# A change to a kernel

A Trainium2 kernel in raw Bass. Each change is traced through the code before it is run; then its result is given, and at the end why.

## The inputs

From the reference program:

~~~python
kernel_name = 'mk_vit_tower_postln_d4_tok_img768_r4_12778d'
~~~

The reference program's inputs, by name, type and shape:

~~~text
x: float32 [16, 3, 128, 128]
L0_tok_W: float32 [192, 768]
L0_attn_Wqkv: float32 [576, 192]
L0_attn_Wproj: float32 [192, 192]
L0_attn_Wv: float32 [16, 256]
L0_attn_bv: float32 [16]
L0_ffn_ln1_w: float32 [192]
L0_ffn_ln1_b: float32 [192]
L0_ffn_ln2_w: float32 [192]
L0_ffn_ln2_b: float32 [192]
L0_ffn_attn_qkv_w: float32 [192, 576]
L0_ffn_attn_qkv_b: float32 [576]
L0_ffn_attn_proj_w: float32 [192, 192]
L0_ffn_attn_proj_b: float32 [192]
L0_ffn_w_g: float32 [192, 8]
L0_ffn_exp_fc_w: float32 [8, 192, 768]
L0_ffn_exp_fc_b: float32 [8, 1, 768]
L0_ffn_exp_proj_w: float32 [8, 768, 192]
L0_ffn_exp_proj_b: float32 [8, 1, 192]
L1_attn_Wq: float32 [192, 192]
L1_attn_bq: float32 [192]
L1_attn_Wk: float32 [192, 192]
L1_attn_bk: float32 [192]
L1_attn_Wv: float32 [192, 192]
L1_attn_bv: float32 [192]
L1_attn_Wo: float32 [192, 192]
L1_attn_bo: float32 [192]
L1_ffn_gate_w: float32 [192, 16]
L1_ffn_gate_b: float32 [16]
L1_ffn_fc1_w: float32 [16, 192, 384]
L1_ffn_fc1_b: float32 [16, 384]
L1_ffn_ln_w: float32 [16, 384]
L1_ffn_ln_b: float32 [16, 384]
L1_ffn_fc2_w: float32 [16, 384, 192]
L1_ffn_fc2_b: float32 [16, 192]
L2_attn_Wqkv: float32 [192, 576]
L2_attn_bqkv: float32 [576]
L2_attn_Wb1: float32 [192, 128]
L2_attn_Wb2: float32 [128, 60]
L2_attn_temperature: float32 [1]
L2_attn_Wproj: float32 [192, 192]
L2_attn_bproj: float32 [192]
L2_attn_ln_w: float32 [192]
L2_attn_ln_b: float32 [192]
L2_attn_mn_w: float32 [16]
L2_attn_mn_b: float32 [16]
L2_ffn_gate_w: float32 [8, 192]
L2_ffn_w13: float32 [8, 1024, 192]
L2_ffn_w2: float32 [8, 192, 512]
L2_ffn_norm_w: float32 [8, 192]
L3_attn_qkv_w: float32 [3, 192, 192]
L3_attn_c_proj_w: float32 [192, 192]
L3_ffn_weight_t: int8 [192, 192]
L3_ffn_bias: float32 [192]
~~~

## The kernel

This version passes the check below. Parts that the changes do not touch are left out, as marked.

~~~python
import math
from contextlib import ExitStack
import numpy as np
import concourse.bass as bass
from concourse import mybir
P = 128
IMAGES, PATCHES = 16, 64
TOKENS = IMAGES * PATCHES
TILES = TOKENS // P
C = 192
KH = C // 2
HEADS, HD = 12, 16
BLOCKS = 3
PAIRS = HEADS // 2
PATCH_IN = 768
KT_PATCH = PATCH_IN // P
BANK = 512
LN_EPS = 1e-5
# ... lines 19 to 48 left out
CAPACITY = TOKENS * 2 * 5 // (4 * 8)
SLOTS = 8 * CAPACITY
ROW_TILES = ((0, P), (P, P), (2 * P, CAPACITY - 2 * P))
CHOICES = 3
# ... lines 53 to 82 left out
def allocate(nc, ctx):
    k = Core()
    k.nc = nc
    def sb(name, shape, dt=F32):
        return ctx.enter_context(nc.sbuf_tensor(name, shape, dt))
    k.S = Signals(nc, ctx)
    k.const = sb("const", [P, CONST_WIDTH])
    k.small = sb("small", [KH + 1, 2, SMALL_WIDTH])
    k.wattn = sb("wattn", [KH + 1, 2, 4 * C])
    k.h = sb("h", [P, TILES, C])
    k.x1 = sb("x1", [P, TILES, C])
    k.ht = sb("ht", [KH + 1, 2, TOKENS])
    k.xs = [sb(f"xs{u}", [P, C]) for u in (0, 1)]
    k.ys = [sb(f"ys{u}", [P, C]) for u in (0, 1)]
    k.ln = {}
    for tag in ("in_", "out_"):
# ... lines 99 to 104 left out
    k.minus_half = sb("minus_half", [P, 2 * HEADS])
    k.ps = ctx.enter_context(nc.psum_tensor("ps", [P, 8, BANK], F32))
    return k
def bank(k, b):
    return k.ps[:, b, :]
def banks(k, b, n):
    return k.ps[:, b:b + n, :].rearrange("p b c -> p (b c)")
def load_constants(nc, k, io):
    S = k.S
    with nc.Block() as block:
# ... lines 115 to 120 left out
        def _(pool):
            nc.gpsimd.memset(k.minus_half[:, :], -0.5)
# ... lines 123 to 126 left out
def embed(nc, k, io):
    S = k.S
    with ExitStack() as own:
        xt = own.enter_context(nc.sbuf_tensor("patches_t", [P, KT_PATCH, TOKENS], F32))
# ... lines 131 to 133 left out
        def _(sp):
            sp.dma_start(w[:, :, :], io["w_embed"]).then_inc(S["w_embed_loaded"], 16)
            for kt in range(0, KT_PATCH, 2):
                sp.dma_start(xt[:, kt, :], io["patches_t"][kt]).then_inc(S[f"patches_loaded{kt}"], 16)
        @block.scalar
        def _(act):
            for kt in range(1, KT_PATCH, 2):
                act.dma_start(xt[:, kt, :], io["patches_t"][kt]).then_inc(S[f"patches_loaded{kt}"], 16)
        @block.tensor
        def _(pe):
            pe.wait_ge(S["w_embed_loaded"], 16)
            for kt in range(KT_PATCH):
                pe.wait_ge(S[f"patches_loaded{kt}"], 16)
                for t in range(TILES):
                    last = nc.tensor.matmul(bank(k, t)[:, 0:C], xt[:, kt, t * P:(t + 1) * P], w[:, kt, :],
                                            start=(kt == 0), stop=(kt == KT_PATCH - 1))
# ... lines 150 to 154 left out
def ln_stats(nc, k, dve, row, tile, tag, eps=LN_EPS):
    S, b = k.S, k.ln[tag]
    nc.vector.bn_stats(b.stats[:, :], row).then_inc(S[tag + "stats_ready"], 1)
    dve.wait_ge(S[tag + "stats_ready"], tile + (S.at(tag + "stats_ready") + 1))
    nc.vector.memset(b.pause[:, :], 0.0)
    nc.vector.bn_aggr(b.meanvar[:, :], b.stats[:, :]).then_inc(S[tag + "meanvar_ready"], 1)
    dve.wait_ge(S[tag + "meanvar_ready"], tile + (S.at(tag + "meanvar_ready") + 1))
    nc.vector.tensor_scalar_add(b.vareps[:, :], b.meanvar[:, 1:2], eps).then_inc(S[tag + "vareps_ready"], 1)
def ln_power(nc, k, pool, tile, tag):
    S, b = k.S, k.ln[tag]
    pool.wait_ge(S[tag + "vareps_ready"], tile + (S.at(tag + "vareps_ready") + 1))
    nc.gpsimd.tensor_tensor(b.rstd[:, :], b.vareps[:, :], k.minus_half[:, 0:1], ALU.pow).then_inc(S[tag + "rstd_ready"], 1)
def ln_apply(nc, k, dve, dst, src, tile, tag):
    S, b = k.S, k.ln[tag]
    dve.wait_ge(S[tag + "rstd_ready"], tile + (S.at(tag + "rstd_ready") + 1))
    return nc.vector.tensor_scalar(dst, src, b.meanvar[:, 0:1], b.rstd[:, :], ALU.subtract, ALU.mult)
LN_SIGNALS = ("stats_ready", "meanvar_ready", "vareps_ready", "rstd_ready")
def tile_of(t, tile):
    return t[:, bass.ds(tile, 1), :].rearrange("p a c -> p (a c)")
def allocate_attention(nc, k, ctx, tag):
    def two(name, shape):
        return [ctx.enter_context(nc.sbuf_tensor(f"{tag}{name}{u}", shape, F32)) for u in (0, 1)]
    a = Core()
    a.xt = two("xt", [KH + 1, 2, P])
    a.qkv = two("qkv", [P, 3, C])
    a.wide = two("wide", [P, 3, HEADS, 2, HD])
    a.qt = two("qt", [P, BLOCKS, P])
    a.kt = two("kt", [P, BLOCKS, 4, PATCHES])
    a.vd = two("vd", [P, PAIRS, 2, 2, HD])
    a.sc = two("sc", [P, HEADS, PATCHES])
    a.pr = two("pr", [P, HEADS, PATCHES])
    a.prt = two("prt", [P, PAIRS, P])
# ... lines 187 to 191 left out
    a.os = two("os", [P, HEADS, HD])
    a.ot = two("ot", [KH + 1, 2, P])
    a.t24 = two("t24", [P, 2 * HEADS])
    a.r24 = two("r24", [P, 2 * HEADS])
    a.tmp = two("tmp", [P, 2, HEADS, HD])
    a.tmp2 = two("tmp2", [P, 2, HEADS, HD])
# ... lines 198 to 201 left out
def clear_attention(nc, k, slots=False):
    a, S = k.a, k.S
    with nc.Block() as block:
# ... lines 205 to 215 left out
        def _(dve):
            for u in (0, 1):
                nc.vector.memset(a.kt[u][:, :, :, :], 0.0)
                nc.vector.memset(a.vd[u][:, :, :, :, :], 0.0)
# ... lines 220 to 232 stand in the diff
    raw = kind == "softmax"
    two = (0, 1)
    score_read = "p_ready" if kind == "linear" else "masked"
    weights_ready = "p_ready" if kind in ("linear", "segments") else "exped"
    scores = banks(k, 3, 2)[:, 0:HEADS * PATCHES]
    turned_p = banks(k, 5, 2)[:, 0:PAIRS * P]
    with ExitStack() as own:
        if kind == "segments":
            bil_w = own.enter_context(nc.sbuf_tensor("bil_w", [KH, PAIRS, 256], F32))
            kft = [own.enter_context(nc.sbuf_tensor(f"kft{u}", [KH, 2, P], F32)) for u in two]
            prod = [own.enter_context(nc.sbuf_tensor(f"prod{u}", [P, HEADS, HD, HD], F32)) for u in two]
        block = own.enter_context(nc.Block())
        def n(name, tile, each=1, more=0):
            return tile * each + (S.at(name) + more + 1)
        @block.sync
        def _(sp):
            sp.dma_start(k.wattn[:, :, :], io["wattn"][layer]).then_inc(S["wattn_loaded"], 16)
            if ahead is not None:
                ahead(sp)
            if kind == "segments":
                sp.dma_start(bil_w[:, :, :], io["bil_w"]).then_inc(S["bil_w_loaded"], 16)
        @block.tensor
        def _(pe):
            pe.wait_ge(S["wattn_loaded"], S.at("wattn_loaded") + 16)
# ... lines 257 to 273 stand in the diff
                        last = nc.tensor.transpose(bank(k, 0)[0:KH, f * P:(f + 1) * P],
                                                   k.xs[u][:, f * KH:(f + 1) * KH], ident)
                    last.then_inc(S["x_turned"], 1)
                if in_c:
                    tile = s - 2
                    pe.wait_ge(S[weights_ready], n(weights_ready, tile))
                    if not (isinstance(tile, int) and tile == 0):
                        pe.wait_ge(S["y_ready"], n("y_ready", tile - 1))
                    for p in range(PAIRS):
# ... lines 283 to 288 stand in the diff
                        pe.wait_ge(S["vd_ready"], n("vd_ready", s - 1))
                    for c in range(3):
                        for f in two:
                            out = banks(k, 1, 2)[:, c * 256:c * 256 + C]
                            last = nc.tensor.matmul(out, a.xt[u][0:KH + f, f, :],
                                                    k.wattn[0:KH + f, f, c * C:(c + 1) * C],
                                                    start=(f == 0), stop=(f == 1))
                    last.then_inc(S["qkv_projected"], 1)
                if in_c:
                    pe.wait_ge(S["prt_ready"], n("prt_ready", s - 2))
                    for p in range(PAIRS):
                        last = nc.tensor.matmul(bank(k, 7)[:, p * 64:(p + 1) * 64], a.prt[u][:, p, :],
# ... lines 301 to 312 stand in the diff
                            pe.wait_ge(S["bil_used"], n("bil_used", s, 6, c - 3))
# ... lines 314 to 326 stand in the diff
                    for m in range(BLOCKS):
                        nc.tensor.transpose(bank(k, 0)[:, m * P:(m + 1) * P],
                                            wide[:, 0, m * P:(m + 1) * P], ident)
                    for m in range(BLOCKS):
                        nc.tensor.matmul(bank(k, 1)[:, m * PATCHES:(m + 1) * PATCHES],
                                         wide[:, 1, m * P:(m + 1) * P], const(k, "fold64"),
# ... lines 333 to 348 stand in the diff
                        for f in two:
                            last = nc.scalar.activation(a.xt[u][0:KH, f, :], bank(k, 0)[0:KH, f * P:(f + 1) * P],
                                                        ACT.Identity, scale=small(k, pre_ln + "_w")[0:KH, f, :],
                                                        bias=small(k, pre_ln + "_b")[0:KH, f, :])
                    else:
                        last = nc.scalar.activation(a.xt[u][0:KH, :, :].rearrange("p f t -> p (f t)"),
                                                    bank(k, 0)[0:KH, 0:2 * P], ACT.Copy)
                    last.then_inc(S["xt_ready"], 1)
                if in_c:
                    act.wait_ge(S["p_turned"], n("p_turned", s - 2))
                    nc.scalar.activation(a.prt[u][:, :, :].rearrange("p a t -> p (a t)"), turned_p,
                                         ACT.Copy).then_inc(S["prt_ready"], 1)
                if in_a:
                    act.wait_ge(S["qkv_projected"], n("qkv_projected", s))
                    src = k.ps[:, 1:3, :].rearrange("p b (c x) -> p (b c) x", c=2)
                    if raw:
                        for b in two:
                            r = slice(64 * b, 64 * b + 64)
                            last = nc.scalar.activation(a.wide[u][r, :, :, b, :],
                                                        src[r, 0:3, 0:C].rearrange("p c (h d) -> p c h d", d=HD), ACT.Copy)
                        last.then_inc(S["wide_ready"], 1)
                    else:
                        nc.scalar.activation(a.qkv[u][:, :, :], src[:, 0:3, 0:C], ACT.Copy).then_inc(S["qkv_ready"], 1)
                    if kind == "segments":
                        act.wait_ge(S["k_turned"], n("k_turned", s))
                        nc.scalar.activation(kft[u][:, :, :].rearrange("p f t -> p (f t)"), bank(k, 0)[0:KH, 0:2 * P],
                                             ACT.Copy).then_inc(S["kft_ready"], 1)
                    if kind == "linear":
                        act.wait_ge(S["clipped"], n("clipped", s))
                        nc.scalar.activation(a.tmp2[u][:, :, :, :], a.tmp[u][:, :, :, :], ACT.Exp).then_inc(S["elu_exp"], 1)
                if in_b and kind != "linear":
# ... lines 380 to 421 stand in the diff
            heads = [P, HEADS, HD]
            score = scores.rearrange("p (h t) -> p h t", t=PATCHES)
            def input_rows(s, u):
                if pre_ln:
                    ln_stats(nc, k, dve, tile_of(k.h, s), s, "in_")
                    ln_apply(nc, k, dve, k.xs[u][:, :], tile_of(k.h, s), s, "in_").then_inc(S["x_ready"], 1)
                else:
                    nc.vector.tensor_copy(k.xs[u][:, :], tile_of(k.h, s)).then_inc(S["x_ready"], 1)
            def bilinear_values(s, u):
                dve.wait_ge(S["qkv_ready"], n("qkv_ready", s))
                for c in range(6):
                    dve.wait_ge(S["bil_ready"], n("bil_ready", s, 6, c))
                    v0 = a.qkv[u][:, 2, 32 * c:32 * c + 32].rearrange("p (h d) -> p h d", h=2)
                    nc.vector.tensor_tensor(
                        prod[u][:, 2 * c:2 * c + 2, :, :], bank(k, c % 3).rearrange("p (h e j) -> p h e j", h=2, e=HD),
                        bcast(v0.unsqueeze(2), [P, 2, HD, HD]), ALU.mult).then_inc(S["bil_used"], 1)
                dve.wait_ge(S["bil_used"], n("bil_used", s, 6, 5))
                nc.vector.tensor_reduce(a.tmp[u][:, 0, :, :].rearrange("p h e -> p (h e)"),
                                        prod[u][:, :, :, :].rearrange("p h e j -> p (h e) j"),
                                        AX.X, ALU.add).then_inc(S["v_summed"], 1)
                dve.wait_ge(S["v_summed"], n("v_summed", s))
                for b in two:
                    r = slice(64 * b, 64 * b + 64)
                    nc.vector.tensor_tensor(a.wide[u][r, 2, :, b, :], a.tmp[u][r, 0, :, :],
                                            bcast(const(k, "bv")[r, :].unsqueeze(1), [64, HEADS, HD]), ALU.add)
                    last = nc.vector.tensor_copy(a.wide[u][r, 0:2, :, b, :],
                                                 a.qkv[u][r, 0:2, :].rearrange("p c (h d) -> p c h d", d=HD))
                last.then_inc(S["wide_ready"], 1)
            def positive_keys(s, u):
                dve.wait_ge(S["qkv_ready"], n("qkv_ready", s))
                nc.vector.tensor_scalar_min(a.tmp[u][:, :, :, :].rearrange("p c h d -> p (c h d)"),
                                            a.qkv[u][:, 0:2, :].rearrange("p c x -> p (c x)"), 0.0).then_inc(S["clipped"], 1)
                g = tile_of(a.gate1, s)
                for b in two:
# ... lines 456 to 461 stand in the diff
                    for c in two:
                        last = nc.vector.scalar_tensor_tensor(
                            out=a.wide[u][r, c, :, b, :], in0=a.qkv[u][r, c, :].rearrange("p (h d) -> p h d", d=HD),
                            scalar=0.0, in1=a.tmp2[u][r, c, :, :], op0=ALU.max, op1=ALU.add)
                last.then_inc(S["wide_ready"], 1)
            def rotated_keys(s, u):
# ... lines 468 to 474 stand in the diff
                dve.wait_ge(S["square_sums"], n("square_sums", s))
                nc.vector.tensor_scalar(a.t24[u][:, :], a.r24[u][:, :], 1.0 / HD, 1.1920928955078125e-07,
                                        ALU.mult, ALU.add).then_inc(S["ms_ready"], 1)
# ... lines 478 to 483 stand in the diff
                dve.wait_ge(S["normed"], n("normed", s))
                half = [P, 2 * HEADS, HD // 2]
# ... lines 486 to 489 left out
                x4 = a.tmp[u][:, :, :, :].rearrange("p c h (s d) -> p (c h s) d", s=2)
# ... lines 491 to 493 left out
                for b in two:
                    r = slice(64 * b, 64 * b + 64)
                    last = nc.vector.tensor_tensor(a.wide[u][r, 0:2, :, b, :], a.tmp[u][r, :, :, :], a.tmp2[u][r, :, :, :], ALU.add)
                last.then_inc(S["wide_ready"], 1)
            def masked_maximum(s, u):
                dve.wait_ge(S["scored"], n("scored", s))
                if kind in ("softmax", "rotary"):
# ... lines 501 to 504 left out
                if kind == "linear":
                    nc.vector.tensor_tensor(a.pr[u][:, :, :], score, bcast(const(k, "causal01").unsqueeze(1), every),
                                            ALU.mult).then_inc(S["p_ready"], 1)
                if kind == "segments":
# ... lines 509 to 526 left out
            def weights(s, u):
                if kind in ("softmax", "rotary"):
                    dve.wait_ge(S["exped"], n("exped", s))
                    nc.vector.tensor_reduce(a.sum[u][:, :], a.pr[u][:, :, :], AX.X, ALU.add).then_inc(S["sum_ready"], 1)
                    dve.wait_ge(S["sum_ready"], n("sum_ready", s))
                    nc.vector.reciprocal(a.rsum[u][:, :], a.sum[u][:, :]).then_inc(S["rsum_ready"], 1)
                if kind == "linear":
                    dve.wait_ge(S["p_ready"], n("p_ready", s))
                    nc.vector.tensor_reduce(a.sum[u][:, :], a.pr[u][:, :, :], AX.X, ALU.add).then_inc(S["sum_ready"], 1)
                    dve.wait_ge(S["sum_ready"], n("sum_ready", s))
                    nc.vector.tensor_scalar_add(a.max[u][:, :], a.sum[u][:, :], 1e-6).then_inc(S["max_ready"], 1)
                    dve.wait_ge(S["max_ready"], n("max_ready", s))
                    nc.vector.reciprocal(a.rsum[u][:, :], a.max[u][:, :]).then_inc(S["rsum_ready"], 1)
                if kind == "segments":
                    dve.wait_ge(S["exped"], n("exped", s))
                    w4 = a.seg[u][:, :, 0:4].rearrange("p h (s t) -> p h s t", t=2)
                    nc.vector.tensor_tensor(w4, a.segp[u][:, :, 0:4].rearrange("p h (s t) -> p h s t", t=2),
                                            bcast(a.segp[u][:, :, 4:6].unsqueeze(3), [P, HEADS, 2, 2]), ALU.add).then_inc(S["w32"], 1)
                    nc.vector.tensor_tensor(a.sc[u][:, :, :], bcast(const(k, "tail01").unsqueeze(1), every),
                                            bcast(a.segp[u][:, :, 7:8], every), ALU.mult).then_inc(S["tail_ready"], 1)
                    dve.wait_ge(S["w32"], n("w32", s))
                    nc.vector.tensor_tensor(a.seg[u][:, :, 0:4], a.seg[u][:, :, 0:4],
                                            bcast(a.segp[u][:, :, 6:7], [P, HEADS, 4]), ALU.add).then_inc(S["w64"], 1)
                    nc.vector.tensor_reduce(a.sum[u][:, :], a.segp[u][:, :, :], AX.X, ALU.add).then_inc(S["sum_ready"], 1)
                    dve.wait_ge(S["w64"], n("w64", s))
                    dve.wait_ge(S["tail_ready"], n("tail_ready", s))
                    nc.vector.tensor_tensor(a.pr[u][:, :, :].rearrange("p h (s t) -> p h s t", t=SEG),
                                            a.sc[u][:, :, :].rearrange("p h (s t) -> p h s t", t=SEG),
                                            bcast(a.seg[u][:, :, 0:4].unsqueeze(3), [P, HEADS, 4, SEG]),
                                            ALU.add).then_inc(S["p_ready"], 1)
                    dve.wait_ge(S["sum_ready"], n("sum_ready", s))
                    nc.vector.reciprocal(a.rsum[u][:, :], a.sum[u][:, :]).then_inc(S["rsum_ready"], 1)
            def normalised(s, u):
                dve.wait_ge(S["rsum_ready"], n("rsum_ready", s))
                dve.wait_ge(S["mixed"], n("mixed", s))
                o = bank(k, 7)[:, 0:2 * C].rearrange("p (h b d) -> p h b d", b=2, d=HD)
                for b in two:
                    r = slice(64 * b, 64 * b + 64)
                    last = nc.vector.tensor_tensor(a.os[u][r, :, :], o[r, :, b, :],
                                                   bcast(a.rsum[u][r, :].unsqueeze(2), [64, HEADS, HD]), ALU.mult)
                last.then_inc(S["o_scaled" if kind == "linear" else "os_ready"], 1)
                if kind == "linear":
                    dve.wait_ge(S["o_scaled"], n("o_scaled", s))
                    nc.vector.tensor_reduce(a.hs[u][:, :], a.os[u][:, :, :], AX.X, ALU.add).then_inc(S["hsum"], 1)
                    dve.wait_ge(S["hsum"], n("hsum", s))
                    nc.vector.scalar_tensor_tensor(out=a.os[u][:, :, :], in0=a.os[u][:, :, :], scalar=float(HD),
# ... lines 573 to 575 left out
                    nc.vector.tensor_tensor(a.hsq[u][:, :, :], a.os[u][:, :, :], a.os[u][:, :, :],
                                            ALU.mult).then_inc(S["hsquared"], 1)
                    dve.wait_ge(S["hsquared"], n("hsquared", s))
                    nc.vector.tensor_reduce(a.hs[u][:, :], a.hsq[u][:, :, :], AX.X, ALU.add).then_inc(S["hsqsum"], 1)
# ... lines 580 to 585 stand in the diff
                    dve.wait_ge(S["hnormed"], n("hnormed", s))
                    nc.vector.tensor_tensor(a.os[u][:, :, :], a.os[u][:, :, :],
                                            bcast(const(k, "mn_w").unsqueeze(1), heads), ALU.mult).then_inc(S["hweighted"], 1)
# ... lines 589 to 628 stand in the diff
            "projected", "y_ready", "rsum_ready", "sum_ready", "max_ready"]
    both += ["in_" + x for x in LN_SIGNALS if pre_ln] + ["out_" + x for x in LN_SIGNALS if not keep]
    if kind != "softmax":
        both.append("qkv_ready")
    both += ["p_ready"] if kind == "linear" else ["centred", "exped", "masked"]
    if kind == "segments":
        both.append("p_ready")
    S.passed(wattn_loaded=16, **dict.fromkeys(both, TILES))
def turn(nc, k, source, target, kind="raw"):
    S = k.S
    two = (0, 1)
    block_of = k.nc.Block()
    with block_of as block:
        def n(name, i, u):
            return i * 2 + (S.at(name) + u + 1)
        @block.vector
        def _(dve):
            with dve.Fori(0, TILES // 2) as i:
                for u in two:
                    tile = i * 2 + u
                    row = tile_of(source, tile)
                    if kind == "ln2":
                        ln_stats(nc, k, dve, row, tile, "in_")
                        dve.wait_ge(S["x_turned"], n("x_turned", i, u))
                        ln_apply(nc, k, dve, k.xs[u][:, :], row, tile, "in_").then_inc(S["x_ready"], 1)
                        dve.wait_ge(S["x_ready"], n("x_ready", i, u))
                        nc.vector.tensor_copy(tile_of(k.rows, tile), k.xs[u][:, :])
# ... lines 656 to 658 left out
        if kind != "raw":
            @block.gpsimd
            def _(pool):
                with pool.Fori(0, TILES // 2) as i:
                    for u in two:
                        ln_power(nc, k, pool, i * 2 + u, "in_")
        @block.tensor
        def _(pe):
            pe.sem_inc(S["x_turned"], 2)
            with pe.Fori(0, TILES // 2) as i:
                for u in two:
                    pe.wait_ge(S["x_ready"], n("x_ready", i, u))
                    pe.wait_ge(S["turned_free"], n("turned_free", i, u))
                    for f in two:
                        last = nc.tensor.transpose(bank(k, u)[0:KH, f * P:(f + 1) * P],
                                                   k.xs[u][:, f * KH:(f + 1) * KH], const(k, "ident"))
                    last.then_inc(S["x_turned"], 1)
        @block.scalar
        def _(act):
            act.sem_inc(S["turned_free"], 2)
            with act.Fori(0, TILES // 2) as i:
                for u in two:
                    act.wait_ge(S["x_turned"], n("x_turned", i, u + 2))
                    for f in two:
# ... lines 683 to 687 left out
                        else:
                            last = nc.scalar.activation(dst, src, ACT.Copy)
# ... lines 690 to 693 left out
    S, a = k.S, k.a
# ... lines 695 to 753 left out
def route(nc, k, layer, io):
    S = k.S
# ... lines 756 to 759 left out
    with ExitStack() as own:
# ... lines 761 to 772 left out
        place, has_room, slot = [sb(nm, [P, top, TILES]) for nm in ("place", "has_room", "slot")]
# ... lines 774 to 783 left out
        def _(pe):
# ... lines 785 to 801 left out
            nc.tensor.matmul(out, const(k, "earlier"), src[:, 0:width, 0:TILES, :].rearrange("p c t e -> p c (t e)"),
                             start=True, stop=False)
# ... lines 804 to 809 left out
            if layer == 1:
                pe.wait_ge(S["tiles_ready"], 1)
                nc.tensor.matmul(bank(k, 3)[:, 16:16 + E], tiles_row[:, :], const(k, "earlier")[0:E, 0:E],
                                 start=True, stop=True).then_inc(S["started"], 1)
                pe.wait_ge(S["combine_ready"], 1)
                for t in range(TILES):
                    last = nc.tensor.transpose(banks(k, 0, 2)[0:E, t * P:(t + 1) * P], k.combine[:, t, :], const(k, "ident"))
# ... lines 817 to 853 left out
        def _(dve):
# ... lines 855 to 921 left out
            if layer == 1:
# ... lines 923 to 941 left out
                nc.vector.tensor_copy(k.slot[:, :, :], slot[:, :, :]).then_inc(S["slots_ready"], 1)
# ... lines 943 to 960 left out
            else:
# ... lines 962 to 972 left out
                nc.vector.tensor_copy(k.slot[:, 0:2, :], slot[:, 0:2, :]).then_inc(S["slots_ready"], 1)
# ... lines 974 to 983 left out
    S.passed(logits_done=1, route_gap=1, route_exp=1, route_step=route.steps,
             prefix_ready=1, ranked=1, slots_ready=1, rows_sent=16 * top * TILES)
def allocate_experts(nc, k, ctx):
    def sb(name, shape):
        return ctx.enter_context(nc.sbuf_tensor(name, shape, F32))
# ... lines 989 to 995 left out
    k.slot = ctx.enter_context(nc.sbuf_tensor("slot", [P, CHOICES, TILES], U32))
# ... lines 997 to 1011 left out
def sorted_experts(nc, k):
    S = k.S
    H = MOES["l1"]["up"] * P
    N = SORTED
    two = (0, 1)
# ... lines 1017 to 1024 left out
    with ExitStack() as own:
        sb = lambda nm, shape: own.enter_context(nc.sbuf_tensor("sorted_" + nm, shape, F32))
        rows = [sb(f"rows{u}", [P, C]) for u in two]
        xt = [sb(f"xt{u}", [KH + 1, 2, P]) for u in two]
# ... lines 1029 to 1061 left out
        def _(pool):
            def step(s, u, low):
                if low < N:
                    pool.wait_ge(S["tile_vareps"], at(s))
                    nc.gpsimd.tensor_tensor(rstd[u][:, :], vareps[u][:, :], k.minus_half[:, 0:1], ALU.pow).then_inc(S["tile_rstd"], 1)
# ... lines 1067 to 1077 left out
                    last = nc.tensor.transpose(bank(k, u)[0:KH, f * P:(f + 1) * P], rows[u][:, f * KH:(f + 1) * KH], const(k, "ident"))
# ... lines 1079 to 1087 left out
                        last = nc.tensor.transpose(bank(k, 4 + u)[:, m * P:(m + 1) * P], normed[u][:, m * P:(m + 1) * P], const(k, "ident"))
# ... lines 1089 to 1112 left out
        def _(act):
            def take_rows(tile, u, low):
# ... lines 1115 to 1119 left out
                nc.scalar.activation(xt[u][0:KH, :, :].rearrange("p f t -> p (f t)"), bank(k, u)[0:KH, 0:2 * P],
                                     ACT.Copy).then_inc(S["tile_xt"], 1)
            def step(s, u, low):
                if low >= 2:
# ... lines 1124 to 1126 left out
                    nc.scalar.activation(hidt[u][:, :], bank(k, 4 + u)[:, 0:H], ACT.Copy).then_inc(S["tile_hidt"], 1)
# ... lines 1128 to 1137 left out
        def _(dve):
# ... lines 1139 to 1162 left out
            nc.vector.memset(xt[1][KH:KH + 1, :, :], 1.0).then_inc(S["ones_set"], 1)
            in_time(dve, step, 4, N - 2)
def rms_rows(nc, k):
    S = k.S
    with ExitStack() as own:
# ... lines 1168 to 1171 left out
        def _(pool):
            pool.wait_ge(S["rms_sums_ready"], 3)
            nc.gpsimd.tensor_tensor(rstd[:, :], sums[:, :], k.minus_half[:, 0:TILES], ALU.pow).then_inc(S["rms_rstd_ready"], 1)
# ... lines 1175 to 1184 left out
def sent_experts(nc, k, io, layer):
    S = k.S
# ... lines 1187 to 1192 left out
    two = (0, 1)
    with ExitStack() as own:
# ... lines 1195 to 1199 left out
        xt = [sb(f"xt{s}", [KH, 2, CAPACITY]) for s in two]
# ... lines 1201 to 1204 left out
        def n(what, i, s, each=1, j=0, credit=0):
            return i * (2 * each) + (S.at(name(what)) + s * each + j + 1 + credit)
# ... lines 1207 to 1343 left out
def collect(nc, k, choices, shared=False):
    S = k.S
    LATE = 2
    rows = SORTED * P if shared else SLOTS
    with ExitStack() as own:
# ... lines 1349 to 1359 left out
        def _(pool):
            for t in range(TILES + LATE):
# ... lines 1362 to 1365 left out
                if t >= LATE:
                    d = t - LATE
                    pool.wait_ge(S["collect_vareps"], S.at("collect_vareps") + d + 1)
                    nc.gpsimd.tensor_tensor(rstd[:, d:d + 1], vareps[:, d:d + 1], k.minus_half[:, 0:1], ALU.pow).then_inc(S["collect_rstd"], 1)
# ... lines 1370 to 1395 left out
    S.passed(collect_vareps=TILES, collect_rstd=TILES, collect_step=collect.steps,
             **{f"rows_back{t}": 16 * choices for t in range(TILES)})
def quantised(nc, k, io):
    S = k.S
    two = (0, 1)
    with ExitStack() as own:
# ... lines 1402 to 1405 left out
        def n(name, i, u, each=1, j=0):
            return i * (2 * each) + (S.at(name) + u * each + j + 1)
# ... lines 1408 to 1423 left out
        def _(pe):
            with pe.Fori(0, TILES // 2) as i:
# ... lines 1426 to 1431 left out
                for u in two:
# ... lines 1433 to 1435 left out
                    last.then_inc(S["projected"], 1)
        @block.scalar
        def _(act):
            act.wait_ge(S["w_int_loaded"], 16)
            nc.scalar.activation(wb[:, :, :], w_int[:, :, :], ACT.Copy)
            with act.Fori(0, TILES // 2) as i:
                for u in two:
                    act.wait_ge(S["x_turned"], n("x_turned", i, u))
                    nc.scalar.activation(xq[u][:, :, :].rearrange("p f t -> p (f t)"), bank(k, 4 * u)[0:KH, 0:2 * P],
                                         ACT.Copy).then_inc(S["xq_ready"], 1)
        @block.vector
        def _(dve):
            with dve.Fori(0, TILES // 2) as i:
# ... lines 1449 to 1457 left out
                for u in two:
                    dve.wait_ge(S["projected"], n("projected", i, u))
                    nc.vector.scalar_tensor_tensor(out=k.ys[u][:, :], in0=bank(k, 4 * u + 1)[:, 0:C], scalar=float(np.float32(0.02 * 0.01)),
                                                   in1=const(k, "l3_bias"), op0=ALU.mult, op1=ALU.add).then_inc(S["masked"], 1)
                for u in two:
                    dve.wait_ge(S["masked"], n("masked", i, u))
                    nc.vector.tensor_tensor(k.ys[u][:, :], k.ys[u][:, :], tile_of(k.h, i * 2 + u), ALU.add).then_inc(S["y_ready"], 1)
                for u in two:
                    tile = i * 2 + u
                    dve.wait_ge(S["y_ready"], n("y_ready", i, u))
                    ln_stats(nc, k, dve, k.ys[u][:, :], tile, "out_")
                    ln_apply(nc, k, dve, tile_of(k.acc, tile), k.ys[u][:, :], tile, "out_").then_inc(S["result_ready"], 1)
# ... lines 1470 to 1604 left out
~~~

## The check

Each version is built for the chip and then run in the instruction-level simulator with its race detector on. The run must end, and the outputs must be finite and agree with the reference within bounds. A version can fail by a data race, a semaphore race, a deadlock, NaN or inf, wrong values, a read of memory that it has not written, or a refusal by the build. The simulator fills memory that was never written with NaN and refuses most reads of bytes that still belong to an earlier tile.

## Change 1, to the kernel above

~~~diff
--- before.py
+++ after.py
@@ -220,13 +220,15 @@
                 nc.vector.memset(a.xt[u][KH:KH + 1, :, :], 1.0)
                 nc.vector.memset(a.ot[u][KH:KH + 1, :, :], 1.0)
 def in_slots(eng, slot):
-    slot(0, 0, True, False, False)
-    slot(1, 1, True, True, False)
-    with eng.Fori(0, TILES // 2 - 1) as i:
-        slot(i * 2 + 2, 0, True, True, True)
-        slot(i * 2 + 3, 1, True, True, True)
-    slot(TILES, 0, False, True, True)
-    slot(TILES + 1, 1, False, False, True)
+    slot(0, 0, True, False, False, True)
+    slot(1, 1, True, True, False, True)
+    with eng.Fori(0, TILES // 2 - 2) as i:
+        slot(i * 2 + 2, 0, True, True, True, True)
+        slot(i * 2 + 3, 1, True, True, True, True)
+    slot(TILES - 2, 0, True, True, True, True)
+    slot(TILES - 1, 1, True, True, True, False)
+    slot(TILES, 0, False, True, True, False)
+    slot(TILES + 1, 1, False, False, True, False)
 def attention(nc, k, io, layer, kind, pre_ln=None, keep=False, ahead=None):
     S, a = k.S, k.a
     scale = {"softmax": HD ** -0.5, "segments": HD ** -0.5, "rotary": 0.12, "linear": 1.0}[kind]
@@ -257,17 +259,20 @@
             if kind == "segments":
                 pe.wait_ge(S["bil_w_loaded"], 16)
             ident = const(k, "ident")
-            def slot(s, u, in_a, in_b, in_c):
-                if in_b:
-                    tile, v = s - 1, 1 - u
-                    pe.wait_ge(S["qk_ready"], n("qk_ready", tile))
-                    if not (isinstance(tile, int) and tile == 0):
-                        pe.wait_ge(S[score_read], n(score_read, tile - 1))
-                    for m in range(BLOCKS):
-                        last = nc.tensor.matmul(scores[:, m * 256:(m + 1) * 256], a.qt[v][:, m, :],
-                                                a.kt[v][:, m, :, :].rearrange("p h t -> p (h t)"),
-                                                start=True, stop=True)
-                    last.then_inc(S["scored"], 1)
+            def turn_out(s, u):
+                pe.wait_ge(S["os_ready"], n("os_ready", s - 2))
+                os = a.os[u][:, :, :].rearrange("p h d -> p (h d)")
+                for f in two:
+                    last = nc.tensor.transpose(bank(k, 5)[0:KH, f * P:(f + 1) * P],
+                                               os[:, f * KH:(f + 1) * KH], ident)
+                last.then_inc(S["o_turned"], 1)
+            def project_out(s, u):
+                pe.wait_ge(S["ot_ready"], n("ot_ready", s - 2))
+                for f in two:
+                    last = nc.tensor.matmul(bank(k, 5)[:, 256:256 + C], a.ot[u][0:KH + f, f, :],
+                                            k.wattn[0:KH + f, f, 3 * C:4 * C], start=(f == 0), stop=(f == 1))
+                last.then_inc(S["projected"], 1)
+            def slot(s, u, in_a, in_b, in_c, in_x):
                 if in_a:
                     pe.wait_ge(S["x_ready"], n("x_ready", s))
                     for f in two:
@@ -283,6 +288,16 @@
                         last = nc.tensor.transpose(turned_p[:, p * P:(p + 1) * P],
                                                    a.pr[u][:, 2 * p:2 * p + 2, :].rearrange("p h t -> p (h t)"), ident)
                     last.then_inc(S["p_turned"], 1)
+                if in_b:
+                    tile, v = s - 1, 1 - u
+                    pe.wait_ge(S["qk_ready"], n("qk_ready", tile))
+                    if not (isinstance(tile, int) and tile == 0):
+                        pe.wait_ge(S[score_read], n(score_read, tile - 1))
+                    for m in range(BLOCKS):
+                        last = nc.tensor.matmul(scores[:, m * 256:(m + 1) * 256], a.qt[v][:, m, :],
+                                                a.kt[v][:, m, :, :].rearrange("p h t -> p (h t)"),
+                                                start=True, stop=True)
+                    last.then_inc(S["scored"], 1)
                 if in_a:
                     pe.wait_ge(S["xt_ready"], n("xt_ready", s))
                     if not (isinstance(s, int) and s == 0):
@@ -301,12 +316,17 @@
                                                 a.vd[u][:, p, :, :, :].rearrange("p a b d -> p (a b d)"),
                                                 start=True, stop=True)
                     last.then_inc(S["mixed"], 1)
+                if in_c and kind not in ("linear", "segments"):
+                    turn_out(s, u)
                 if in_a and kind == "segments":
                     pe.wait_ge(S["qkv_ready"], n("qkv_ready", s))
                     for f in two:
                         last = nc.tensor.transpose(bank(k, 0)[0:KH, f * P:(f + 1) * P],
                                                    a.qkv[u][:, 1, f * KH:(f + 1) * KH], ident)
                     last.then_inc(S["k_turned"], 1)
+                if in_c and kind == "segments":
+                    turn_out(s, u)
+                if in_a and kind == "segments":
                     pe.wait_ge(S["kft_ready"], n("kft_ready", s))
                     for c in range(6):
                         if c >= 3:
@@ -314,13 +334,8 @@
                         nc.tensor.matmul(bank(k, c % 3), kft[u][:, c // 3, :],
                                          bil_w[:, 2 * (c % 3):2 * (c % 3) + 2, :].rearrange("p a b -> p (a b)"),
                                          start=True, stop=True).then_inc(S["bil_ready"], 1)
-                if in_c:
-                    pe.wait_ge(S["os_ready"], n("os_ready", s - 2))
-                    os = a.os[u][:, :, :].rearrange("p h d -> p (h d)")
-                    for f in two:
-                        last = nc.tensor.transpose(bank(k, 5)[0:KH, f * P:(f + 1) * P],
-                                                   os[:, f * KH:(f + 1) * KH], ident)
-                    last.then_inc(S["o_turned"], 1)
+                if in_c and kind != "linear":
+                    project_out(s, u)
                 if in_a:
                     pe.wait_ge(S["wide_ready"], n("wide_ready", s))
                     wide = a.wide[u][:, :, :, :, :].rearrange("p c h b d -> p c (h b d)")
@@ -333,16 +348,22 @@
                                          start=True, stop=True)
                     nc.tensor.matmul(bank(k, 2)[:, 0:2 * C], const(k, "fold128"), wide[:, 2, :],
                                      start=True, stop=True).then_inc(S["folded"], 1)
-                if in_c:
-                    pe.wait_ge(S["ot_ready"], n("ot_ready", s - 2))
-                    for f in two:
-                        last = nc.tensor.matmul(bank(k, 5)[:, 256:256 + C], a.ot[u][0:KH + f, f, :],
-                                                k.wattn[0:KH + f, f, 3 * C:4 * C], start=(f == 0), stop=(f == 1))
-                    last.then_inc(S["projected"], 1)
+                if in_c and kind == "linear":
+                    turn_out(s, u)
+                    project_out(s, u)
             in_slots(pe, slot)
         @block.scalar
         def _(act):
-            def slot(s, u, in_a, in_b, in_c):
+            def take_qk(s, u):
+                act.wait_ge(S["folded"], n("folded", s))
+                nc.scalar.activation(a.qt[u][:, :, :].rearrange("p m t -> p (m t)"), bank(k, 0)[:, 0:3 * P], ACT.Copy)
+                for j in range(4):
+                    r = slice(32 * j, 32 * j + 32)
+                    last = nc.scalar.activation(a.kt[u][r, :, j, :],
+                                                bank(k, 1)[r, 0:BLOCKS * PATCHES].rearrange("p (m t) -> p m t", m=BLOCKS),
+                                                ACT.Copy)
+                last.then_inc(S["qk_ready"], 1)
+            def slot(s, u, in_a, in_b, in_c, in_x):
                 if in_a:
                     act.wait_ge(S["x_turned"], n("x_turned", s))
                     if pre_ln:
@@ -380,42 +401,38 @@
                     act.wait_ge(S["centred"], n("centred", s - 1))
                     src, dst = (a.seg, a.segp) if kind == "segments" else (a.sc, a.pr)
                     nc.scalar.activation(dst[1 - u][:, :, :], src[1 - u][:, :, :], ACT.Exp, scale=scale).then_inc(S["exped"], 1)
+                if in_a and kind == "linear":
+                    take_qk(s, u)
                 if in_c:
                     act.wait_ge(S["o_turned"], n("o_turned", s - 2))
                     nc.scalar.activation(a.ot[u][0:KH, :, :].rearrange("p f t -> p (f t)"), bank(k, 5)[0:KH, 0:2 * P],
                                          ACT.Copy).then_inc(S["ot_ready"], 1)
-                if in_a:
-                    act.wait_ge(S["folded"], n("folded", s))
-                    nc.scalar.activation(a.qt[u][:, :, :].rearrange("p m t -> p (m t)"), bank(k, 0)[:, 0:3 * P], ACT.Copy)
-                    for j in range(4):
-                        r = slice(32 * j, 32 * j + 32)
-                        last = nc.scalar.activation(a.kt[u][r, :, j, :],
-                                                    bank(k, 1)[r, 0:BLOCKS * PATCHES].rearrange("p (m t) -> p m t", m=BLOCKS),
-                                                    ACT.Copy)
-                    last.then_inc(S["qk_ready"], 1)
+                if in_a and kind != "linear":
+                    take_qk(s, u)
             in_slots(act, slot)
         @block.gpsimd
         def _(pool):
-            def slot(s, u, in_a, in_b, in_c):
-                if in_a and pre_ln:
-                    ln_power(nc, k, pool, s, "in_")
-                if in_a and kind == "rotary":
-                    pool.wait_ge(S["ms_ready"], n("ms_ready", s))
-                    nc.gpsimd.tensor_tensor(a.r24[u][:, :], a.t24[u][:, :], k.minus_half[:, :], ALU.pow).then_inc(S["rms_ready"], 1)
+            def slot(s, u, in_a, in_b, in_c, in_x):
                 if in_b and kind != "linear":
                     pool.wait_ge(S["max_ready"], n("max_ready", s - 1))
                     t, w = (a.seg, 8) if kind == "segments" else (a.sc, PATCHES)
                     nc.gpsimd.tensor_tensor(t[1 - u][:, :, :], t[1 - u][:, :, :],
                                             bcast(a.max[1 - u][:, :].unsqueeze(2), [P, HEADS, w]),
                                             ALU.subtract).then_inc(S["centred"], 1)
+                if in_a and kind == "rotary":
+                    pool.wait_ge(S["ms_ready"], n("ms_ready", s))
+                    nc.gpsimd.tensor_tensor(a.r24[u][:, :], a.t24[u][:, :], k.minus_half[:, :], ALU.pow).then_inc(S["rms_ready"], 1)
                 if in_c and kind == "linear":
                     pool.wait_ge(S["hvar_ready"], n("hvar_ready", s - 2))
                     nc.gpsimd.tensor_tensor(a.r24[u][:, 0:HEADS], a.t24[u][:, 0:HEADS], k.minus_half[:, 0:HEADS],
                                             ALU.pow).then_inc(S["hrstd_ready"], 1)
+                if in_x and pre_ln:
+                    ln_power(nc, k, pool, s + 1, "in_")
                 if in_c and not keep:
                     ln_power(nc, k, pool, s - 2, "out_")
-            if pre_ln or kind != "linear" or not keep:
-                in_slots(pool, slot)
+            if pre_ln:
+                ln_power(nc, k, pool, 0, "in_")
+            in_slots(pool, slot)
         @block.vector
         def _(dve):
             every = [P, HEADS, PATCHES]
@@ -456,6 +473,7 @@
                     r = slice(64 * b, 64 * b + 64)
                     nc.vector.tensor_tensor(a.wide[u][r, 2, :, b, :], a.qkv[u][r, 2, :].rearrange("p (h d) -> p h d", d=HD),
                                             bcast(g[r, :].unsqueeze(2), [64, HEADS, HD]), ALU.mult)
+            def positive_keys_spread(s, u):
                 dve.wait_ge(S["elu_exp"], n("elu_exp", s))
                 for b in two:
                     r = slice(64 * b, 64 * b + 64)
@@ -468,7 +486,6 @@
                 dve.wait_ge(S["qkv_ready"], n("qkv_ready", s))
                 qk = a.qkv[u][:, 0:2, :].rearrange("p c x -> p (c x)")
                 x = a.tmp[u][:, :, :, :].rearrange("p c h d -> p (c h) d")
-                y = a.tmp2[u][:, :, :, :].rearrange("p c h d -> p (c h) d")
                 nc.vector.tensor_tensor(x.rearrange("p h d -> p (h d)"), qk, qk, ALU.mult).then_inc(S["squared"], 1)
                 dve.wait_ge(S["squared"], n("squared", s))
                 nc.vector.tensor_reduce(a.r24[u][:, :], x, AX.X, ALU.add).then_inc(S["square_sums"], 1)
@@ -478,6 +495,9 @@
                 for b in two:
                     r = slice(64 * b, 64 * b + 64)
                     nc.vector.tensor_copy(a.wide[u][r, 2, :, b, :], a.qkv[u][r, 2, :].rearrange("p (h d) -> p h d", d=HD))
+            def rotated_keys_spread(s, u):
+                x = a.tmp[u][:, :, :, :].rearrange("p c h d -> p (c h) d")
+                y = a.tmp2[u][:, :, :, :].rearrange("p c h d -> p (c h) d")
                 dve.wait_ge(S["rms_ready"], n("rms_ready", s))
                 nc.vector.tensor_tensor(x, a.qkv[u][:, 0:2, :].rearrange("p c (h d) -> p (c h) d", d=HD),
                                         bcast(a.r24[u][:, :].unsqueeze(2), [P, 2 * HEADS, HD]), ALU.mult).then_inc(S["normed"], 1)
@@ -580,6 +600,8 @@
                     dve.wait_ge(S["hsqsum"], n("hsqsum", s))
                     nc.vector.tensor_scalar(a.t24[u][:, 0:HEADS], a.hs[u][:, :], 1.0 / HD, LN_EPS * HD * HD,
                                             ALU.mult, ALU.add).then_inc(S["hvar_ready"], 1)
+            def normalised_heads(s, u):
+                if kind == "linear":
                     dve.wait_ge(S["hrstd_ready"], n("hrstd_ready", s))
                     nc.vector.tensor_tensor(a.os[u][:, :, :], a.os[u][:, :, :],
                                             bcast(a.r24[u][:, 0:HEADS].unsqueeze(2), heads), ALU.mult).then_inc(S["hnormed"], 1)
@@ -589,40 +611,56 @@
                     dve.wait_ge(S["hweighted"], n("hweighted", s))
                     nc.vector.tensor_tensor(a.os[u][:, :, :], a.os[u][:, :, :],
                                             bcast(const(k, "mn_b").unsqueeze(1), heads), ALU.add).then_inc(S["os_ready"], 1)
-            def slot(s, u, in_a, in_b, in_c):
-                if in_a:
-                    input_rows(s, u)
+            def take_values(s, u):
+                dve.wait_ge(S["folded"], n("folded", s))
+                if not (isinstance(s, int) and s < 2):
+                    dve.wait_ge(S["mixed"], n("mixed", s - 2))
+                v = bank(k, 2)[:, 0:2 * C].rearrange("p (a h b d) -> p a h b d", a=PAIRS, h=2, b=2)
+                for h in two:
+                    r = slice(64 * h, 64 * h + 64)
+                    last = nc.vector.tensor_copy(a.vd[u][r, :, h, :, :].rearrange("p a b d -> p a (b d)"),
+                                                 v[r, :, h, :, :].rearrange("p a b d -> p a (b d)"))
+                last.then_inc(S["vd_ready"], 1)
+            def residual(tile, u):
+                dve.wait_ge(S["projected"], n("projected", tile))
+                nc.vector.tensor_tensor(tile_of(k.x1, tile) if keep else k.ys[u][:, :], tile_of(k.h, tile),
+                                        bank(k, 5)[:, 256:256 + C], ALU.add).then_inc(S["y_ready"], 1)
+                if not keep:
+                    dve.wait_ge(S["y_ready"], n("y_ready", tile))
+                    ln_stats(nc, k, dve, k.ys[u][:, :], tile, "out_")
+            def slot(s, u, in_a, in_b, in_c, in_x):
                 if in_b:
                     masked_maximum(s - 1, 1 - u)
-                if in_a and kind == "segments":
-                    bilinear_values(s, u)
+                    if kind == "linear":
+                        weights(s - 1, 1 - u)
                 if in_a and kind == "linear":
                     positive_keys(s, u)
                 if in_a and kind == "rotary":
                     rotated_keys(s, u)
                 if in_c:
                     normalised(s - 2, u)
-                if in_b:
+                if in_a and kind == "segments":
+                    bilinear_values(s, u)
+                if in_a and kind == "linear":
+                    positive_keys_spread(s, u)
+                if in_c:
+                    normalised_heads(s - 2, u)
+                if in_b and kind != "linear":
                     weights(s - 1, 1 - u)
+                if in_x:
+                    input_rows(s + 1, 1 - u)
+                if in_a and kind == "rotary":
+                    rotated_keys_spread(s, u)
+                early = kind != "linear"
+                if in_c and early:
+                    residual(s - 2, u)
                 if in_a:
-                    dve.wait_ge(S["folded"], n("folded", s))
-                    if not (isinstance(s, int) and s < 2):
-                        dve.wait_ge(S["mixed"], n("mixed", s - 2))
-                    v = bank(k, 2)[:, 0:2 * C].rearrange("p (a h b d) -> p a h b d", a=PAIRS, h=2, b=2)
-                    for h in two:
-                        r = slice(64 * h, 64 * h + 64)
-                        last = nc.vector.tensor_copy(a.vd[u][r, :, h, :, :].rearrange("p a b d -> p a (b d)"),
-                                                     v[r, :, h, :, :].rearrange("p a b d -> p a (b d)"))
-                    last.then_inc(S["vd_ready"], 1)
-                if in_c:
-                    tile = s - 2
-                    dve.wait_ge(S["projected"], n("projected", tile))
-                    nc.vector.tensor_tensor(tile_of(k.x1, tile) if keep else k.ys[u][:, :], tile_of(k.h, tile),
-                                            bank(k, 5)[:, 256:256 + C], ALU.add).then_inc(S["y_ready"], 1)
-                    if not keep:
-                        dve.wait_ge(S["y_ready"], n("y_ready", tile))
-                        ln_stats(nc, k, dve, k.ys[u][:, :], tile, "out_")
-                        ln_apply(nc, k, dve, tile_of(k.h, tile), k.ys[u][:, :], tile, "out_")
+                    take_values(s, u)
+                if in_c and not early:
+                    residual(s - 2, u)
+                if in_c and not keep:
+                    ln_apply(nc, k, dve, tile_of(k.h, s - 2), k.ys[u][:, :], s - 2, "out_")
+            input_rows(0, 0)
             in_slots(dve, slot)
     both = ["x_ready", "x_turned", "xt_ready", "qkv_projected", "wide_ready", "folded", "qk_ready", "vd_ready",
             "scored", "p_turned", "prt_ready", "mixed", "os_ready", "o_turned", "ot_ready",
~~~

### Trace

1. Hunks in order.
 - `in_slots`: new flag `in_x`. Fori trips go from `TILES // 2 - 1` to `TILES // 2 - 2`, with two peeled slots.
 - PE: `turn_out` and `project_out` (bank 5, `os_ready`, `ot_ready`) become helpers and are called at different places per kind. The scores matmuls (banks 3 and 4, `qk_ready`, `score_read`) move from the head of the slot to after the `p_turned` transposes.
 - ACT: `take_qk` (banks 0 and 1, `folded`, `qk_ready`) is a helper, placed before the `ot` copy for linear and after it otherwise.
 - Pool: centring moves first, `ln_power` for `in_` runs one tile ahead, and tile 0 is handled before the slots.
 - DVE: `positive_keys`, `rotated_keys` and `normalised` are split. `input_rows(s + 1, 1 - u)` runs a slot early (`xs`), and `residual` and `take_values` are reordered (bank 5, bank 2, `vd`).

2. Slot counts. TOKENS is 1024, so TILES is 8. Slots 0 and 1 are explicit, Fori runs 2 trips for slots 2 to 5, and then come 6, 7, 8, 9. `in_x` is true for slots 0 to 6, giving `input_rows` tiles 1 to 7, plus `input_rows(0, 0)`. That is 8 increments of `x_ready`, matching `S.passed(... TILES)`. Pool gives `ln_power` tiles 0 and then 1 to 7, also 8. These counts close.

3. Does the early `input_rows(s + 1, 1 - u)` overwrite `xs[1 - u]` while PE still reads it for tile s-1? In slot s, DVE first runs `masked_maximum(s - 1, ...)`, whose `dve.wait_ge(S["scored"], ...)` covers tile s-1. PE increments `scored` for s-1 only after `pe.wait_ge(S["qk_ready"], n("qk_ready", tile))`. That value comes from ACT after `folded`, later than the x transposes of s-1. In slot 0, `xs[1]` has no reader in this call. Closed by the `scored` wait.

4. Deadlock, softmax.
 - Slot s on PE needs `x_ready(s)`, which DVE gives in slot s-1 before `take_values(s-1)`.
 - `exped(s-2)` came from ACT in slot s-1.
 - `y_ready(s-3)` comes from `residual` in DVE slot s-1. Its `projected(s-3)` is posted by PE in slot s-1 before the fold.
 - `mixed(s-2)` needs `prt_ready(s-2)`, and ACT's `prt` copy follows only `x_turned(s)` and `p_turned(s-2)`, both already issued.
 - `os_ready(s-2)` comes from `normalised`, behind `scored(s-1)` and `mixed(s-2)`, both issued earlier on PE.
 - `ot_ready(s-2)` comes after ACT's `exped(s-1)`, which needs `centred(s-1)`; Pool does that first, and `max_ready` belongs to `masked_maximum` (its middle lines are left out).
 No cycle is found.

5. Deadlock, other kinds.
 - Rotary: `rms_ready(s)` on Pool follows `centred(s-1)`. DVE asks for it after `weights(s-1)` and `input_rows(s+1)`. Any order is served.
 - Segments: `k_turned` precedes `turn_out`, and `bil_ready` follows it. DVE runs `normalised` before `bilinear_values`, which agrees.
 - Linear: DVE `normalised` needs only `mixed` from another engine. `elu_exp` needs `clipped`, posted before. ACT takes `folded` before `o_turned`, as PE issues them. No cycle.

6. Bank 5. `turned_p` covers banks 5 and 6. `turn_out` overwrites bank 5 after ACT has read it, because PE passed `pe.wait_ge(S["prt_ready"], n("prt_ready", s - 2))` in the same slot. The projection at columns 256 to 447 is issued after `ot_ready`, so ACT's read of bank 5 is over. DVE's `residual` read ends at `y_ready(s-2)`, which PE awaits in slot s+1 before the next `p_turned` transposes. Closed.

7. Banks 1 and 2. The qkv matmuls of tile s overwrite the folds of tile s-1. ACT's read of bank 1 ends at `qk_ready(s-1)`, awaited by the scores block, which still stands before the qkv block. DVE's read of bank 2 ends at `vd_ready(s-1)`, awaited by `pe.wait_ge(S["vd_ready"], n("vd_ready", s - 1))`. Closed.

8. Bank 0. Who orders ACT's read of tile s-1 before the x transposes of tile s? The reader is `nc.scalar.activation(a.qt[u]..., bank(k, 0)[:, 0:3 * P], ACT.Copy)`, after `folded(s-1)` and before `qk_ready(s-1)`. The writer is `nc.tensor.transpose(bank(k, 0)[0:KH, f * P:(f + 1) * P], ...)`: partitions 0 to 95, columns 0 to 255, inside the bytes being read.
 In the old slot, the scores block with its `qk_ready(s-1)` wait stood ahead of this transpose on PE. In the new slot, `if in_a: pe.wait_ge(S["x_ready"], n("x_ready", s))` comes first and the `qk_ready` wait comes later.

9. Could `x_ready(s)` imply the read is done? Take slot 0 into slot 1.
 - DVE: `input_rows(0, 0)`, then slot 0 runs `input_rows(1, 1)` and posts `x_ready` to base+2. In softmax it has waited on neither `folded(0)` nor `qk_ready(0)` at that point.
 - PE: posts `folded(0)` with the bank 2 matmul, enters slot 1, finds `x_ready` at base+2, and starts the transpose into bank 0.
 - ACT: wakes on that same `folded(0)` and starts the 384-column copy out of bank 0.
 The two touch one bank and the same quadrants, with no path from ACT's read to PE's write. In a middle trip, s = 4, `x_ready(4)` is posted in DVE slot 3 before `take_values(3)`, again without `qk_ready(3)`.

10. Does linear escape? In later slots PE waits `ot_ready(s-3)` at the end of slot s-1, and ACT issues `take_qk(s-1)` ahead of that `ot` copy, so some order exists there. In slots 0 and 1 `in_c` is false, so the passage from slot 0 to slot 1 has no such wait, and the gap is in every kind. The Trainium skill's PSUM page says TensorE writing while ScalarE reads the same bank and quadrant is a `PSUM_COLLISION`, not arbitrated.

11. Remaining places. `take_values` writes `vd[u]` after `mixed(s - 2)`, which closes it. The `out_` statistics now sit between `residual` and a later `ln_apply`, but use `k.ln["out_"]`, separate from `in_`, and `ln_apply` still waits `rstd_ready`. `in_slots(pool, slot)` is now unconditional.

12. Weighing. Counts, wait cycles, `xs`, and banks 1, 2 and 5 close. Bank 0 does not: the x transpose for tile 1 and the `qt` copy for tile 0 are unordered and become ready at nearly the same moment in the first attention call. The build has no reason to refuse it, so the forecast is that the race detector reports a data race on PSUM bank 0 before values are compared.

Verdict before the run: it fails with a data race (chance of passing: 4 in 100).

### Result

The version failed with a data race.

~~~text
PsumBankConflict: PSUM bank conflict (core 0): Activation READ(ps) and the earlier PE WRITE(ps) both use PSUM bank 0, partitions 0-31, and nothing orders them: the earlier instruction is PE instruction #73 and engine Activation is only synchronized with PE instructions through #71.
Prior Instruction I-238 :  PE Matmult out=[dt.float32@ps_set+128:[[4096, 96], [1, 128]]] in=[dt.float32@const_set:[[1181, 128], [1, 128]], dt.float32@xs1_set+96:[[192, 128], [1, 96]]] start_tensor_calc=True stop_tensor_calc=True is_transpose=True tile_size=(128, 128) tile_position=(0, 0)  update:S[x_turned]++1
Current Instruction I-593 : ACT Activation wait:S[folded]>=1 out=[dt.float32@a_qt0_set:[[384, 128], [1, 384]]] in=[dt.float32@ps_set:[[4096, 128], [1, 384]], 0, 1, 0] func=ActivationFunctionType.Copy 
~~~

## Trying a fix

Steps 8 and 9 found it. PE #73, `x_turned` transpose of `xs1_set`, writes bank 0 for tile 1; ACT's `a_qt0_set` copy, waiting `folded`>=1, reads it for tile 0 and knows PE only through #71. The transposes need `qk_ready(s-1)` first.

~~~diff
--- before.py
+++ after.py
@@ -276,4 +276,6 @@
                 if in_a:
                     pe.wait_ge(S["x_ready"], n("x_ready", s))
+                    if in_b:
+                        pe.wait_ge(S["qk_ready"], n("qk_ready", s - 1))
                     for f in two:
                         last = nc.tensor.transpose(bank(k, 0)[0:KH, f * P:(f + 1) * P],
~~~

`qk_ready` for tile s-1 rises on ACT's last copy out of bank 1, after its bank 0 read, so the transposes of tile s can no longer meet that read. ACT reaches this increment in slot s-1 using only PE work already issued there, so no wait cycle appears and no count changes. The later wait before the scores matmuls stays for the slot without `in_a`. The remaining risk is a hidden second race in the reordered kinds. Chance of passing: 88 in 100.

The patched version passed the check.

The simulator found no race or deadlock in the patched version; it was not run on a chip. The patch cures the fault. In the slots with `in_a`, it gives up any overlap of the `x_turned` and `p_turned` transposes with the copies in `take_qk(s - 1)`. Moving the wait and the x transposes behind the `p_turned` block would spare the latter. Besides PE work, ACT's path to `qk_ready` needs Pool's `centred` or, for linear, DVE's `clipped`.

## Why change 1 failed

A wait protects only the PE work issued after it, so a PE write to a PSUM bank and quadrant that another engine reads must come after some wait that orders that read before it. Before the change the scores block, with its `qk_ready` wait, stood at the head of the slot and protected the x transposes as well, although it was written for `qt` and `kt`.

A chip could be harmed (not run): the collision rule of step 10 applies if the two accesses meet, and the transpose can also overwrite q before it is copied.

The trace in hindsight. Steps 8 and 9 decided it, and they hold. Step 10 is right about the linear kind, and the same gap also lies between slots 1 and 2, since `in_c` is false in slot 1 too. Step 4 leans on the left-out middle of `masked_maximum`. That no deadlock arises is supported by the patched version, which keeps the new slot schedule and adds one wait on PE.

To carry over. When a PE block is moved later in a software-pipelined slot, list the waits that move with it and check each PSUM write now ahead of them for a bank that another engine may still be reading, beginning with the first slots, where the late-stage waits are absent.
